# A change to a kernel

A Trainium2 kernel in raw Bass. Each change is traced through the code before it is run; then its result is given, and at the end why.

## The inputs

From the reference program:

~~~python
kernel_name = 'mk_recurrent_d1_jaxref_r8_7c90e2'
_drawn_inputs = setup_inputs
def setup_inputs(seed: int=0):
    np.random.seed(seed)
    _w = jnp.asarray
    def _L0_attn_setup():
        import jax, jax.numpy as jnp
        import numpy as np
        D_MODEL = 256
        NUM_HEADS = 16
        HEAD_DIM = D_MODEL // NUM_HEADS
        SCALE = HEAD_DIM ** (-0.5)
        ALPHA = 1.0
        key = jax.random.key(seed)
        ks = jax.random.split(key, 9)
        B, T = (2, 256)
        s = 0.02
        w = lambda k: jax.random.normal(k, (D_MODEL, D_MODEL), jnp.float32) * s
        b = lambda k: jax.random.normal(k, (D_MODEL,), jnp.float32) * s
        return {'x': jax.random.normal(ks[0], (B, T, D_MODEL), jnp.float32), 'q_w': w(ks[1]), 'q_b': b(ks[2]), 'k_w': w(ks[3]), 'k_b': b(ks[4]), 'v_w': w(ks[5]), 'v_b': b(ks[6]), 'o_w': w(ks[7]), 'o_b': b(ks[8])}
    _L0_attn_in = _L0_attn_setup()
    def _L0_ffn_setup():
        import jax, jax.numpy as jnp
        import numpy as np
        NUM_EXPERTS = 8
        HIDDEN = 256
        INTER = 256
        TOP_K = 2
        key = jax.random.key(seed)
        ks = jax.random.split(key, 7)
        hidden_states = jax.random.normal(ks[0], (4, 256, HIDDEN), dtype=jnp.float32)
        gate_w = jax.random.normal(ks[1], (HIDDEN, NUM_EXPERTS), dtype=jnp.float32) * 0.02
        fc1_w = jax.random.normal(ks[2], (NUM_EXPERTS, HIDDEN, INTER), dtype=jnp.float32) * 0.02
        fc1_b = jnp.zeros((NUM_EXPERTS, INTER), dtype=jnp.float32)
        fc2_w = jax.random.normal(ks[3], (NUM_EXPERTS, INTER, HIDDEN), dtype=jnp.float32) * 0.02
        fc2_b = jnp.zeros((NUM_EXPERTS, HIDDEN), dtype=jnp.float32)
        alpha = jax.random.normal(ks[4], (NUM_EXPERTS,), dtype=jnp.float32)
        return {'hidden_states': hidden_states, 'gate_w': gate_w, 'fc1_w': fc1_w, 'fc1_b': fc1_b, 'fc2_w': fc2_w, 'fc2_b': fc2_b, 'alpha': alpha}
    _L0_ffn_in = _L0_ffn_setup()
    _d = {'L0_attn_x': _L0_attn_in['x'], 'L0_attn_q_w': _L0_attn_in['q_w'], 'L0_attn_q_b': _L0_attn_in['q_b'], 'L0_attn_k_w': _L0_attn_in['k_w'], 'L0_attn_k_b': _L0_attn_in['k_b'], 'L0_attn_v_w': _L0_attn_in['v_w'], 'L0_attn_v_b': _L0_attn_in['v_b'], 'L0_attn_o_w': _L0_attn_in['o_w'], 'L0_attn_o_b': _L0_attn_in['o_b'], 'L0_ffn_gate_w': _L0_ffn_in['gate_w'], 'L0_ffn_fc1_w': _L0_ffn_in['fc1_w'], 'L0_ffn_fc1_b': _L0_ffn_in['fc1_b'], 'L0_ffn_fc2_w': _L0_ffn_in['fc2_w'], 'L0_ffn_fc2_b': _L0_ffn_in['fc2_b'], 'L0_ffn_alpha': _L0_ffn_in['alpha']}
    _x0 = _d['L0_attn_x']
    _d['L0_attn_x'] = jax.random.normal(jax.random.fold_in(jax.random.key(seed), 1), (4, 1024, 256), dtype=_x0.dtype)
    del _x0
    return _d
def setup_inputs(seed=0):
    import zlib
    import numpy as np
    out = dict(_drawn_inputs(seed))
    spreads = {'L0_ffn_fc1_b': (0.0, 0.8), 'L0_ffn_fc2_b': (0.0, 0.8)}
    factors = {'L0_attn_q_w': 8.0,
     'L0_attn_q_b': 8.0,
     'L0_attn_k_w': 8.0,
     'L0_attn_k_b': 8.0,
     'L0_attn_v_w': 8.0,
     'L0_attn_v_b': 8.0,
     'L0_attn_o_w': 8.0,
     'L0_attn_o_b': 8.0,
     'L0_ffn_gate_w': 8.0,
     'L0_ffn_fc1_w': 8.0,
     'L0_ffn_fc2_w': 8.0,
     'L0_ffn_alpha': 8.0}
    for name, (base, spread) in spreads.items():
        noise = np.random.default_rng([zlib.crc32(name.encode()), seed]).standard_normal(out[name].shape)
        drawn = base * np.exp(spread * noise) if base else spread * noise
        out[name] = jnp.asarray(drawn.astype(out[name].dtype))
    for name, factor in factors.items():
        out[name] = (out[name] * factor).astype(out[name].dtype)
    return out
~~~

## The kernel

This version passes the check below. Parts that the changes do not touch are left out, as marked.

~~~python
import concourse.bass as bass
from concourse import mybir
from contextlib import ExitStack
fp32 = mybir.dt.float32
bf16 = mybir.dt.bfloat16
i32 = mybir.dt.int32
ALU = mybir.AluOpType
ACT = mybir.ActivationFunctionType
AX = mybir.AxisListType
P = 128
B, T, D = 4, 1024, 256
W = D + 1
H, HD = 16, 16
E = 8
KT = D // P
TB = T // P
NT = B * TB
HQ = 4
NQ = B * H // HQ
QF = HQ * HD
SCALE = HD ** -0.5
EPS = 1e-5
NEG = -3.0e38
BANK = 512
K_PART = (0, 0, 1, 1, 0, 2)
Q_PART = (0, 1, 0, 1, 2, 0)
NSPLIT = 3
DATA_ROWS = len(K_PART) * HD
DECAY_ROWS = (TB - 1) + 2
SCORE_ROWS = DATA_ROWS + DECAY_ROWS
ALL_ROWS = SCORE_ROWS + NSPLIT
PIECES = []
for ib in range(TB):
    width = P * (ib + 1)
    if width > BANK:
        PIECES += [(ib, 0, h, 1, BANK) for h in range(HQ)]
        width -= BANK
    PIECES += [(ib, P * (ib + 1) - width, h, BANK // width, width) for h in range(0, HQ, BANK // width)]
NP = len(PIECES)
TYPES = [[[(0, h, 0)] for h in range(HQ)]]
# ... lines 41 to 43 left out
NTY = len(TYPES)
UNITS = [(k, n, parts) for k, units in enumerate(TYPES) for n, parts in enumerate(units)]
NU = 2 * len(UNITS)
LAST_OF_TYPE = [2 * sum(len(u) for u in TYPES[:k + 1]) for k in range(NTY)]
SLOT = {(k, u): HQ * (k % 2) + ((u + 2) % HQ if k == 0 else u) for k, u, _ in UNITS}
NSLOT = 2 * HQ
ITEMS_AFTER = (2, 0, 0, 2, 1, 2, 0, 2, 1, 0, 1, 2, 1, 1, 1, 1, 0, 1, 1, 1, 1, 1, 1, 0, 2, 3, 1, 1, 1, 1, 1, 1, 1, 2, 2, 0)
BATCH_AFTER = (4, 11, 24, 25, 33)
LAST_BATCH_AFTER = (2, 12, 20, 28, NU - 1)
ITEMS_BEFORE_BATCH = (0, 1, 1, 2, 1)
BETWEEN_BATCHES = ((2, 5, 10), (17, 21, 27))
COUNTS_STEP = 22
MAXIMA_STEP = 26
PIECE_BANKS = SCORE_BANKS = 3
assert len(BATCH_AFTER) == len(ITEMS_BEFORE_BATCH) == NTY and len(ITEMS_AFTER) == NU
SHARES_STEP = 27
COUNTS_AT = 20
ROUTE_FROM = 3
EVACUATE = 5
AHEAD = 14
AHEAD_OF_MAXIMA = 4
PACE = 2
def masked_by_vector(piece):
    ib, lo, h, heads, width = PIECES[piece]
    return lo + width == P * (ib + 1)
def stream(ahead, more=2):
    items = [("piece", ahead, i) for i in range(AHEAD if ahead else 0, NP)]
    items += [("piece", ahead + 1, i) for i in range(AHEAD_OF_MAXIMA)] + [("maxima", ahead, 0)]
    items += [("piece", ahead + 1, i) for i in range(AHEAD_OF_MAXIMA, AHEAD)]
    return [item for item in items if item[1] <= more]
PRO = len(stream(0))
SKIP = 16
WIN = len(stream(1))
assert WIN % PIECE_BANKS == 0 and NU % SCORE_BANKS == 0 and WIN == sum(ITEMS_AFTER)
AUG = 3
ROUNDS = 4
FIRST_TAIL = 1 + AUG * ROUNDS
LAST_ITEM = PRO + 1 + WIN * (NQ - 2) + len(stream(1, more=1))
MOVE_FROM = 2
PADS_FROM = MOVE_FROM + 1
PADS_STEP = 31
SLOTS = (2 * B * T + E * (P - 1)) // P
CH = 4
EARLY = 2
INVERT_BESIDE = 12
SPLIT_BESIDE = 15
TURN_BIAS = 1
STEP = 2 * CH
MOVES = [NT * r // (FIRST_TAIL - MOVE_FROM) for r in range(FIRST_TAIL - MOVE_FROM + 1)]
assert max(b - a for a, b in zip(MOVES, MOVES[1:])) <= CH
PIECE = 2 * P
A_PIECES = KT * T // PIECE
NORMALISE_BESIDE = {tile + n: (b, n) for b, tile in ((1, 12), (2, 31), (3, 50)) for n in range(A_PIECES)}
X_PAIRS_BESIDE = range(25, SLOTS, 3)
CT = BANK // P
CHUNKS = 2
assert CHUNKS * CT == TB
PLAIN = 1
HALF = CT // 2
WARMING = 16
FIRST_BANK = (6, 3)
ZERO_TILES = E
KEY_WEIGHTS = ("wk", "kb")
WEIGHTS = ("wq", "qb", "wv", "gate")
CONSTS = ("idb", "mask", "maskT")
LATE_CONSTS = ("num", "before", "alpha", "wo", "ob", "vb")
NCONST = len(CONSTS) + len(LATE_CONSTS) + 2 * AUG
DEEP = 4
DEEP_Y = 8
PAIRS = TB // 2
assert DEEP == PAIRS
AHEAD_OF_PRODUCT = 2
def skewed(stages, begin):
    for n in range(begin, SLOTS):
        for what, ahead in stages:
            if 0 <= n + ahead < SLOTS:
                what(n + ahead, (n + ahead) % STEP)
def first_item(q):
    return PRO + WIN * q + (q > 0)
def items_of(q):
    items = stream(1, more=NQ - 1 - q)
    return items[:COUNTS_AT] + [("counts", 0, 0)] + items[COUNTS_AT:] if q == 0 else items
def items_at(i, n):
    steps = 8 * CHUNKS * (B - PLAIN)
    at = 8 * i + n
    count = lambda k: max(0, -(-(k - SKIP) * PRO // (steps - SKIP)))
    return count(at + 1) - count(at)
def is_last(q):
    return isinstance(q, int) and q == NQ - 1
def in_turn(ahead, what):
    for m in range(AHEAD_OF_PRODUCT):
        ahead(m)
    for m in range(NT // 2):
        what(m)
        if m + AHEAD_OF_PRODUCT < NT // 2:
            ahead(m + AHEAD_OF_PRODUCT)
def attention_moe_kernel(nc, x, wqT, wkT, wvT, woT, qb, kb, vb, ob, gate, w1, b1, w2, b2, alpha,
# ... lines 141 to 144 left out
    with ctx:
        def sb(name, shape, dt=fp32):
            return ctx.enter_context(nc.sbuf_tensor(name, shape, dt))
        def sem(name):
            return ctx.enter_context(nc.semaphore(name))
        k_parts = nc.dram_tensor("k_parts", [NSPLIT, NQ * QF, T], bf16).ap()
        q_parts = nc.dram_tensor("q_parts", [NSPLIT, NQ * QF, T], bf16).ap()
        xn_dram = nc.dram_tensor("xn_dram", [B * T, D], fp32).ap()
        a_dram = nc.dram_tensor("a_dram", [B * D, T], fp32).ap()
        sum_dram = nc.dram_tensor("sum_dram", [NQ * HQ, T], fp32).ap()
        inv_dram = nc.dram_tensor("inv_dram", [NQ * HQ, T], fp32).ap()
        xs_dram = nc.dram_tensor("xs_dram", [(SLOTS + E) * P, W], fp32).ap()
        y_dram = nc.dram_tensor("y_dram", [2 * B * T + 2 * E * P, D], fp32).ap()
# ... lines 158 to 161 left out
        wq_sb = sb("wq_sb", [P, KT, D])
# ... lines 163 to 168 left out
        vb_sb = sb("vb_sb", [P, D])
        ob_sb = sb("ob_sb", [P, D])
        w1_sb = sb("w1_sb", [P, E * KT, D])
        w2_sb = sb("w2_sb", [P, E * KT, D])
        alpha_sb = sb("alpha_sb", [P, E])
        num_sb = sb("num_sb", [P, numbers.shape[1]])
        idf = sb("idf", [P, P])
        idb = sb("idb", [P, P], bf16)
        maskT_sb = sb("maskT_sb", [P, P], bf16)
        before_sb = sb("before_sb", [P, 2 * P], bf16)
        v_all = sb("v_all", [P, NQ, TB, QF])
        logits = sb("logits", [P, NT, E])
        weight = sb("weight", [P, NT, 2])
        slot = sb("slot", [P, NT, 2], i32)
        tile_expert = sb("tile_expert", [P, SLOTS], i32)
        y_row_of = sb("y_row_of", [P, SLOTS], i32)
        y_row = sb("y_row", [P, NT, 2], i32)
        blank = sb("blank", [P, W + P // 2])
        zeros = blank[:, 1:W]
        wide_mask = blank[:, :].bitcast(bf16)
        mask_sb = wide_mask[:, 2 * W:2 * W + P]
        pad_slot = sb("pad_slot", [P, E], i32)
        spare_f = sb("spare_f", [P, E, 2])
        spare = sb("spare", [P, E, 2], i32)
        ARENA = 16 * 1024 + CH
        arena = sb("arena", [P, ARENA])
        at = [0]
        def cut(cols, dt=fp32):
            words = cols if dt == fp32 else cols // 2
            a = arena[:, at[0]:at[0] + words]
            at[0] += words
            assert at[0] <= ARENA
            return a if dt == fp32 else a.bitcast(dt)
        def cut_parts():
            return [cut(NSPLIT * BANK, bf16).rearrange("p (s t) -> p s t", s=NSPLIT) for _ in range(4)]
        parts = [cut_parts()]
        xnT = [cut(KT * BANK).rearrange("p (k t) -> p k t", k=KT) for _ in range(CHUNKS)]
        last_parts = at[0]
        parts += [cut_parts()]
        after_probs = at[0]
        xb = [cut(CT * D).rearrange("p (t d) -> p t d", d=D) for _ in range(CHUNKS)]
        xnb = [cut(CT * D).rearrange("p (t d) -> p t d", d=D) for _ in range(CHUNKS)]
        whole = [[cut(BANK) for _ in range(4)] for _ in range(CHUNKS)]
        at[0] = ARENA - 2 * E * D
        gat = [cut(NT * E).rearrange("p (t e) -> p t e", e=E) for _ in range(6)]
# ... lines 214 to 250 left out
        def cut_pairs(n):
            return [cut(4 * D).rearrange("p (t k d) -> p t k d", t=2, k=2) for _ in range(n)]
# ... lines 253 to 276 left out
        std = sb("std", [P, CT])
        rstd = sb("rstd", [P, CHUNKS, CT])
        shift = sb("shift", [P, CHUNKS, CT])
        ps = ctx.enter_context(nc.psum_tensor("ps", [P, 8 * BANK], fp32))
        def bank(n, k=1):
            return ps[:, n * BANK:(n + k) * BANK]
        def piece_bank(base, i):
            return bank(((base if isinstance(base, int) else PRO) + i) % PIECE_BANKS)
        def score_bank(q, i):
            return bank(i % 6) if is_last(q) else bank(PIECE_BANKS + i % SCORE_BANKS)
        ident_in = sem("ident_in"); key_in = sem("key_in"); x_half = [sem(f"x_half{n}") for n in range(2)]; xn_half = sem("xn_half"); weights_in = sem("weights_in"); consts_in = sem("consts_in")
        bias_ready = sem("bias_ready"); wk_scaled = sem("wk_scaled")
        x_in = [sem(f"x_in{c}") for c in range(CHUNKS)]; rstd_ready = sem("rstd_ready")
        var_ready = sem("var_ready"); std_ready = sem("std_ready"); xn_ready = sem("xn_ready")
        xn_out = [sem(f"xn_out{c}") for c in range(CHUNKS)]
        xpose_done = sem("xpose_done"); xT_ready = sem("xT_ready")
        proj_done = sem("proj_done"); first_done = sem("first_done"); proj_out = sem("proj_out"); split_done = sem("split_done")
        parts_out = [sem(f"parts_out{c}") for c in range(CHUNKS)]
        v_done = sem("v_done"); v_out = sem("v_out")
        ln_step = sem("ln_step"); split_step = sem("split_step"); gate_step = sem("gate_step")
        m_step = sem("m_step")
        passed = sem("passed")
        gap_ready = sem("gap_ready"); gexp_ready = sem("gexp_ready")
        picked = sem("picked"); counts_out = sem("counts_out"); shares_ready = sem("shares_ready")
        route_step = sem("route_step"); summed = sem("summed"); bases_ready = sem("bases_ready"); routed = sem("routed")
        zeros_set = sem("zeros_set"); pads_ready = sem("pads_ready"); xs_zero = sem("xs_zero")
        rows_ready = sem("rows_ready"); x_moved = sem("x_moved"); scattered = sem("scattered")
        row_taken = sem("row_taken")
        moe_w_in = sem("moe_w_in")
        ones_set = sem("ones_set"); vq_ready = sem("vq_ready")
        aug_in = [sem(f"aug_in{n}") for n in range(AUG)]
        piece_done = sem("piece_done"); piece_used = sem("piece_used")
        m_split = sem("m_split"); mT_ready = sem("mT_ready"); m_in = sem("m_in")
        s_done = sem("s_done"); exp_done = sem("exp_done")
        pv_done = sem("pv_done"); o_out = sem("o_out")
        o_stored = sem("o_stored"); sums_in = sem("sums_in"); inverse_ready = sem("inverse_ready")
        inverse_out = sem("inverse_out"); inverse_in = sem("inverse_in"); a_normed = sem("a_normed")
        xg_in = [sem(f"xg_in{n}") for n in range(CH)]
        t1_done = sem("t1_done"); xgT_out = sem("xgT_out"); l1_done = sem("l1_done"); h_out = sem("h_out")
        g_done = sem("g_done"); w1_ready = sem("w1_ready"); l2_done = sem("l2_done")
        y_out = sem("y_out"); y_stored = [sem(f"y_stored{n}") for n in range(STEP)]
        x_all_in = sem("x_all_in"); a_in = [sem(f"a_in{b}") for b in range(B)]
        ya_in = [sem(f"ya_in{n}") for n in range(DEEP_Y)]
# ... lines 320 to 322 left out
        SIDES = [(side, m) for side in range(2) for m in range(KT)]
# ... lines 324 to 334 left out
        def spread(ap, n):
            return bass.AP(ap.tensor, ap.offset, [list(x) for x in ap.ap] + [[0, n]])
        def over(ap, n):
            return bass.AP(ap.tensor, ap.offset, [list(ap.ap[0]), [0, n]] + [list(x) for x in ap.ap[1:]])
        def many_zeros(n):
            return bass.AP(zeros.tensor, zeros.offset, [list(zeros.ap[0]), [0, n], [1, D]])
        best, first, second, gap, gexp, where, norm, low = col
        block = ctx.enter_context(nc.Block())
        @block.sync
        def _(sp):
# ... lines 345 to 348 left out
            def load_x_chunk(b, c):
                sp.dma_start(xb[c], x_t[:, bass.ds(TB * b + CT * c, CT), :]).then_inc(x_in[c], 16)
# ... lines 351 to 367 left out
            def store_normalised(i, b, c):
                sp.wait_ge(xn_ready, i + 1)
                sp.wait_ge(xn_half, 1)
                sp.dma_start(xn_t[:, bass.ds(TB * b + CT * c, CT), :], xnb[c]).then_inc(xn_out[c], 16)
            def chunk(b, c, more):
# ... lines 373 to 375 left out
                for n, (side, m) in enumerate(SIDES):
                    sp.wait_ge(split_done, 4 * i + n + 9)
                    dst = (k_parts, q_parts)[side]
                    sp.dma_start(dst[:, bass.ds(b * D + m * P, P), c * BANK:(c + 1) * BANK].rearrange("s p t -> p s t"),
                                 parts[c][n]).then_inc(parts_out[c], 16)
                    if b == PLAIN and c == 0 and n < 2:
# ... lines 382 to 402 left out
            def load_rows(q, n, g):
                rows = slice(HD * (g // 2), HD * (g // 2 + 1))
                aug, src, part = ((k_aug, k_parts, K_PART), (q_aug, q_parts, Q_PART))[g % 2]
                sp.dma_start(aug[n][rows, :, :],
                             src[part[g // 2], bass.ts(q, QF), :].rearrange("(h d) t -> d h t", d=HD)
                             ).then_inc(aug_in[n], 16)
            def load_maxima(q, n):
                sp.wait_ge(mT_ready, q + 1)
                for s in range(NSPLIT):
                    dst = k_aug[n][SCORE_ROWS + s:SCORE_ROWS + s + 1, :, :]
                    rows = mT[s * TB * HQ:(s + 1) * TB * HQ, :]
                    sp.dma_start(dst.rearrange("o h (t i) -> o (h t) i", t=TB), rows).then_inc(m_in, 16)
            def store_head(q, h):
                sp.wait_ge(o_out, q + 2)
                row = 2 * HD * h
                sp.dma_start(a_dram[bass.ds(QF * q + HD * h, HD), :], oT[row:row + HD, :]).then_inc(o_stored, 16)
                sp.dma_start(sum_dram[bass.ds(HQ * q + h, 1), :].rearrange("o (s w) -> o s w", s=HD),
                             oT[row + HD:row + HD + 1, :].rearrange("o (s w) -> o s w", s=HD)
                             ).then_inc(o_stored, 16)
            def store_quad(q):
                for h in range(HQ):
                    store_head(q, h)
            def of_batches(heads, lo, hi):
                return heads[B * HQ * lo:B * HQ * hi, :].rearrange("(b r) (s w) -> (r s) b w", r=B * HQ, w=P)
            def load_sums(lo, hi):
                sp.wait_ge(o_stored, 16 * 2 * HQ * (HQ * hi + 1))
                sp.dma_start(sums[:, lo:hi, :], of_batches(sum_dram, lo, hi)).then_inc(sums_in, 16)
            def store_inverses(n, lo, hi):
                sp.wait_ge(inverse_ready, hi)
                sp.dma_start(of_batches(inv_dram, lo, hi), sums[:, lo:hi, :]).then_inc(inverse_out, 16)
            def load_inverses(n, b, first, count):
                sp.wait_ge(inverse_out, 16 * n + 16)
                if b > 0:
                    sp.wait_ge(a_normed, b)
                per = P // HD
                for g in range(first, first + count):
                    row = inv_dram[KT * per * b + g:KT * per * b + g + 1, :]
                    sp.dma_start(inverse[HD * g:HD * (g + 1), :, :],
                                 bass.AP(row.tensor, row.offset, [[0, HD], [per * T, KT], [1, T]])
                                 ).then_inc(inverse_in, 16)
            def load_a(b):
                sp.dma_start(a_all[:, b, :, :], a_f[:, b, :, :]).then_inc(a_in[b], 16)
# ... lines 445 to 452 left out
            def window(q, n, also=lambda: None):
                if 0 < q < NQ - 2:
                    for g in range(2 * len(K_PART)):
                        sp.wait_ge(s_done, NU * q + 1 + PACE * g // 2)
                        load_rows(q + 2, (n + 2) % AUG, g)
                if q > 0:
                    store_quad(q - 1)
                also()
                if q + 1 < NQ:
                    load_maxima(q + 1, (n + 1) % AUG)
# ... lines 463 to 483 left out
            def load_tile(n, j):
                sp.wait_ge(t1_done, n + 1)
                if n >= CH:
                    sp.wait_ge(row_taken, n - CH + 1)
                sp.dma_start(x_move[:, j, :], xs_dram[bass.ts(n, P), :]).then_inc(xg_in[j], 16)
# ... lines 489 to 495 left out
            def load_x_pair(m):
                sp.dma_start(x_all[:, bass.ts(m, 2), :], x_t[:, bass.ts(m, 2), :]).then_inc(x_all_in, 16)
# ... lines 498 to 519 left out
                    if n == X_PAIRS_BESIDE[0]:
                        sp.wait_ge(s_done, NU * NQ + 1)
                    load_x_pair(next(pairs))
            def load_y(m, j):
                sp.dma_start(ya[j].rearrange("p t k d -> p t (k d)"), y_t[:, 2 * m:2 * m + 2, :]).then_inc(ya_in[j], 16)
            for j in range(STEP):
                sp.wait_ge(y_stored[j], 16 * len(range(j, SLOTS, STEP)))
            sp.wait_ge(a_normed, B)
            for j in range(DEEP_Y):
                load_y(j, j)
            sp.wait_ge(x_all_in, 16 * NT // 2)
            for m in range(NT // 2):
                if m + DEEP_Y < NT // 2:
                    sp.wait_ge(gsum_done, m + 1)
                    load_y(m + DEEP_Y, m % DEEP_Y)
                sp.wait_ge(fin_done, m + 1)
                sp.dma_start(out_t[:, 2 * m:2 * m + 2, :], x_all[:, 2 * m:2 * m + 2, :]).then_inc(stored, 16)
            sp.wait_ge(stored, 16 * NT // 2)
        @block.gpsimd
        def _(pool):
            pool.sem_inc(split_done, 8)
            nc.gpsimd.memset(zeros, 0.0).then_inc(zeros_set, 1)
            for n in range(AUG):
                nc.gpsimd.memset(v_q[n][:, :, :, HD:2 * HD], 1.0).then_inc(ones_set, 1)
            def chunk(b, c):
                i = CHUNKS * b + c
                for n in range(4):
                    pool.wait_ge(split_step, 4 * i + n + 1)
                    nc.gpsimd.tensor_tensor(parts[c][n][:, 2, :], whole[c][n], parts[c][n][:, 1, :],
                                            ALU.subtract).then_inc(split_done, 1)
            with pool.Fori(0, B) as b:
                for c in range(CHUNKS):
                    chunk(b, c)
            def take_v(q, n):
                nc.gpsimd.tensor_copy(v_q[n][:, :, :, 0:HD],
                                      v_all[:, q, :, :].rearrange("p t (h d) -> p t h d", d=HD)
                                      ).then_inc(vq_ready, 1)
            def next_v(q, n):
                pool.wait_ge(pv_done, NTY * q + 3)
                take_v(q + 1, (n + 1) % AUG)
            pool.wait_ge(v_out, NT)
            take_v(0, 0)
            pool.wait_ge(consts_in, 16 * NCONST)
            nc.gpsimd.tensor_copy(y_row[:, :, :], y_row_f.rearrange("p (t k) -> p t k", k=2)).then_inc(rows_ready, 1)
            nc.gpsimd.tensor_scalar(spare_f[:, :, :], y_row_f[:, 0:2 * E].rearrange("p (t k) -> p t k", k=2),
                                    float(2 * B * T), None, ALU.add).then_inc(zeros_set, 1)
            pool.wait_ge(zeros_set, 2)
            nc.gpsimd.tensor_copy(spare[:, :, :], spare_f[:, :, :]).then_inc(zeros_set, 1)
            pool.wait_ge(zeros_set, 3)
            pool.dma_start(xs_t[:, SLOTS - ZERO_TILES:SLOTS, 1:W], many_zeros(ZERO_TILES)).then_inc(xs_zero, 16)
            pool.dma_start(xs_t[:, SLOTS - ZERO_TILES:SLOTS, 0:1], spare[:, :, 0:1].bitcast(fp32),
                           allow_slow_non_contiguous=True).then_inc(xs_zero, 16)
            step = [0]
            def after(ins):
                step[0] += 1
                ins.then_inc(route_step, 1)
                pool.wait_ge(route_step, step[0])
            def total(dst, src):
                n = src.shape[-1]
                while n > 2:
                    half = (n + 1) // 2
                    after(nc.gpsimd.tensor_tensor(src[:, :, 0:n - half], src[:, :, 0:n - half], src[:, :, half:n],
                                                  ALU.add))
                    n = half
                after(nc.gpsimd.tensor_tensor(dst, src[:, :, 0], src[:, :, 1], ALU.add))
            pool.wait_ge(counts_out, 1)
            after(nc.gpsimd.tensor_copy(gat[4], of_tile))
            src, dst, by = gat[4], upto_tile, 1
            while by < NT:
                nc.gpsimd.tensor_copy(dst[:, 0:by, :], src[:, 0:by, :])
                after(nc.gpsimd.tensor_tensor(dst[:, by:, :], src[:, by:, :], src[:, 0:NT - by, :], ALU.add))
                src, dst, by = dst, src, 2 * by
            assert src is upto_tile
# ... lines 593 to 595 left out
            for k, share in ((0, first), (1, low)):
                after(nc.gpsimd.tensor_tensor(gat[0], gat[1 + 2 * k], over(alpha_sb[:, :], NT), ALU.mult))
                total(where, gat[0])
                after(nc.gpsimd.tensor_tensor(weight[:, :, k], where, share, ALU.mult))
            after(nc.gpsimd.tensor_tensor(dst, src, of_tile, ALU.subtract))
            after(nc.gpsimd.tensor_tensor(dst, dst, ahead_in, ALU.add))
            pool.wait_ge(bases_ready, 1)
            after(nc.gpsimd.tensor_tensor(dst, dst, over(base, NT), ALU.add))
            for k in range(2):
                after(nc.gpsimd.tensor_tensor(gat[0], gat[1 + 2 * k], dst, ALU.mult))
                total(slot_f[:, :, k], gat[0])
            after(nc.gpsimd.tensor_copy(slot[:, :, :], slot_f))
            pool.sem_inc(routed, 1)
            next_v(1, 1)
            def clear_pads(e, q):
                pool.wait_ge(pads_ready, 1)
                pool.wait_ge(xs_zero, 32 + 16 * e)
                nc.gpsimd.tensor_copy(blank[:, 0:1].bitcast(i32), spare[:, e, 1:2]).then_inc(zeros_set, 1)
                pool.wait_ge(zeros_set, 4 + e)
                pool.wait_ge(exp_done, NU * q + PADS_STEP + SCORE_BANKS + 1)
                nc.gpsimd.indirect_dma_start(
                    out=xs_dram, in_=blank[:, 0:W], in_offset=None,
                    out_offset=bass.IndirectOffsetOnAxis(ap=pad_slot[:, e:e + 1], axis=0)).then_inc(xs_zero, 16)
            def normalise(b, n):
                if n == 0:
                    pool.wait_ge(inverse_in, 16 * P // HD * (b + 1))
                    pool.wait_ge(a_in[b], 16)
                k, cols = n * PIECE // T, slice(n * PIECE % T, n * PIECE % T + PIECE)
                ins = nc.gpsimd.tensor_tensor(a_all[:, b, k, cols], a_all[:, b, k, cols], inverse[:, k, cols], ALU.mult)
                if n == A_PIECES - 1:
                    ins.then_inc(a_normed, 1)
# ... lines 627 to 663 left out
        def _(act):
# ... lines 665 to 668 left out
            def roots(i):
                act.wait_ge(var_ready, i + 1)
                nc.scalar.activation(std[:, :], veps[:, :], ACT.Sqrt).then_inc(std_ready, 1)
            def take_transposed(i, c, k):
                act.wait_ge(xpose_done, 2 * i + k + 3)
                nc.scalar.activation(xnT[c][:, k, :], bank(6), ACT.Copy).then_inc(xT_ready, 1)
            def normalise(i, b, c):
                act.wait_ge(rstd_ready, i + 1)
                if i > 0:
                    act.wait_ge(xpose_done, 2 * i)
                act.wait_ge(xn_out[c], 16 * b + 16)
                for t in range(HALF if i == 0 else CT):
                    ins = nc.scalar.activation(xnb[c][:, t, :], xb[c][:, t, :], ACT.Identity,
                                               bias=shift[:, c, t:t + 1], scale=rstd[:, c, t:t + 1])
                ins.then_inc(xn_ready, 1)
            def second_part(i, n):
                act.wait_ge(proj_out, 4 * i + n + 3)
                nc.scalar.activation(parts[i % CHUNKS][n][:, 1, :], whole[i % CHUNKS][n], ACT.Copy).then_inc(split_step, 1)
            def take_values(i, b, c, t):
                act.wait_ge(v_done, 4 * i + t + 1)
                nc.scalar.activation(v_all[:, bass.ts(b, HQ), CT * c + t, :],
                                     bank(7)[:, 0:D].rearrange("p (g f) -> p g f", f=QF), ACT.Copy)
                nc.scalar.activation(logits[:, TB * b + CT * c + t, :], bank(7)[:, D:D + E], ACT.Copy).then_inc(v_out, 1)
            def chunk(b, c, more):
                i = CHUNKS * b + c
# ... lines 694 to 724 left out
            def evacuate(q):
                act.wait_ge(o_stored, 16 * 2 * HQ * (q + 1))
                act.wait_ge(pv_done, NTY * q + NTY + 3)
                nc.scalar.activation(oT, bank(6, 2), ACT.Copy).then_inc(o_out, 1)
            def window(q, first=False):
                for i in range(NU):
# ... lines 731 to 751 left out
            def x_evacuate(n, j):
                act.wait_ge(t1_done, n + 1 + CH)
                nc.scalar.activation(xgT[j % CH], bank(j % 2)[:, 0:D], ACT.Copy).then_inc(xgT_out, 1)
            def gelu(n, j):
                act.wait_ge(h_out, n + 3)
                nc.scalar.activation(hid[j % CH], hid[j % CH], ACT.Gelu).then_inc(g_done, 1)
            def take_weights(n, j):
                e = act.value_load(tile_expert[0:1, bass.ds(n, 1)], min_val=0, max_val=E - 1)
                act.wait_ge(w1_ready, n)
                act.wait_ge(l1_done, n - 1)
                nc.scalar.activation(w1_now[j % 2], w1_sb[:, bass.ds(e * KT, KT), :], ACT.Copy).then_inc(w1_ready, 1)
# ... lines 763 to 771 left out
            def scale_first(m):
                j = m % DEEP
                act.wait_ge(ya_in[m % DEEP_Y], 16 * (m // DEEP_Y) + 16)
                if m >= DEEP:
                    act.wait_ge(sg_done, m - DEEP + 1)
                for i in range(2):
                    ins = nc.scalar.activation(gsum[j][:, i * D:(i + 1) * D], ya[m % DEEP_Y][:, i, 0, :], ACT.Identity,
                                               scale=weight[:, 2 * m + i, 0:1])
                ins.then_inc(y_scaled, 1)
            def silu(m):
                act.wait_ge(gsum_done, m + 1)
                nc.scalar.activation(gsum[m % DEEP], gsum[m % DEEP], ACT.Silu).then_inc(silu_done, 1)
            in_turn(scale_first, silu)
        @block.vector
        def _(dve):
# ... lines 787 to 805 left out
            def inverse_roots(i, c):
                dve.wait_ge(std_ready, i + 1)
                nc.vector.reciprocal(rstd[:, c, :], std[:, :]).then_inc(ln_step, 1)
                dve.wait_ge(ln_step, 3 * i + 3)
                nc.vector.scalar_tensor_tensor(shift[:, c, :], mv[:, c, :, 0], -1.0, rstd[:, c, :],
                                               ALU.mult, ALU.mult).then_inc(rstd_ready, 1)
            def rest(i, c, n):
                side, m = SIDES[n]
                dve.wait_ge(first_done, 4 * i + n + 1)
                dve.wait_ge(split_done, 4 * i + n + 1)
                nc.vector.scalar_tensor_tensor(whole[c][n], bank(4 + n % 2), (kbs_sb, qb_sb)[side][:, m:m + 1],
                                               parts[c][n][:, 0, :], ALU.add, ALU.subtract).then_inc(proj_out, 1)
            def chunk(b, c, more, item=lambda n: None):
                i = CHUNKS * b + c
                for n in range(4):
                    item(2 * n)
                    rest(i, c, n)
                    item(2 * n + 1)
                    if n == 1 and more > 1:
                        statistics(i + 2, b + 1, c)
                    if n == 3 and more > 1:
                        inverse_roots(i + 2, c)
# ... lines 828 to 847 left out
            def split_maxima(q, s):
                dve.wait_ge(piece_used, s + PIECE_BANKS + 1)
                nc.vector.tensor_copy(mparts[0], mxa[:, :, 0:TB]).then_inc(m_step, 1)
                dve.wait_ge(m_step, 3 * q + 1)
                nc.vector.tensor_tensor(mrest[:, :, :], mxa[:, :, 0:TB], mparts[0], ALU.subtract).then_inc(m_step, 1)
                dve.wait_ge(m_step, 3 * q + 2)
                nc.vector.tensor_copy(mparts[1], mrest[:, :, :]).then_inc(m_step, 1)
                dve.wait_ge(m_step, 3 * q + 3)
                nc.vector.tensor_tensor(mparts[2], mrest[:, :, :], mparts[1], ALU.subtract).then_inc(m_split, 1)
            def take_maxima(q, s, banks):
                dve.wait_ge(piece_done, s + 1)
                if not isinstance(q, int) or q > 0:
                    dve.wait_ge(m_in, 48 * q)
                nc.vector.tensor_copy(mT[:, :], banks.bitcast(bf16)[0:NSPLIT * TB * HQ, 0:P]).then_inc(mT_ready, 1)
                dve.wait_ge(mT_ready, q + 1)
                dve.sem_inc(piece_used, 1)
            def invert_sums(b):
                nc.vector.reciprocal(sums[:, b, :], sums[:, b, :]).then_inc(inverse_ready, 1)
            def take_counts(s, banks):
                dve.wait_ge(piece_done, s + 1)
                nc.vector.tensor_copy(counts.rearrange("p h t e -> p (h t e)"), banks).then_inc(counts_out, 1)
                dve.wait_ge(counts_out, 1)
                dve.sem_inc(piece_used, 1)
# ... lines 871 to 893 left out
            dve.wait_ge(xpose_done, 4)
            nc.vector.tensor_copy(xnT[0][:, 1, :], bank(FIRST_BANK[1])).then_inc(xT_ready, 1)
            statistics(1, 0, 1)
            inverse_roots(1, 1)
# ... lines 898 to 903 left out
            def next_items(i):
                def after_step(n):
                    for _ in range(items_at(i, n)):
                        s, item = next(ahead_of_windows)
                        follow_item(0, 0, s, item)
                return after_step
# ... lines 910 to 913 left out
            def after(ins):
                step[0] += 1
                ins.then_inc(gate_step, 1)
            def settled():
                dve.wait_ge(gate_step, step[0])
# ... lines 919 to 935 left out
            def choose_experts():
                dve.wait_ge(v_out, NT)
                dve.wait_ge(split_done, 4 * CHUNKS * B + 8)
                yield from choose(logits[:, :, :], best, gat[1])
                after(nc.vector.scalar_tensor_tensor(gat[2], gat[1], NEG, logits[:, :, :], ALU.mult, ALU.add))
                yield
                settled()
                yield from choose(gat[2], second, gat[3])
                nc.vector.tensor_tensor(gap, second, best, ALU.subtract).then_inc(gap_ready, 1)
                nc.vector.tensor_tensor(picked_b[:, :, :], gat[1], gat[3], ALU.add).then_inc(picked, 1)
# ... lines 946 to 1007 left out
            def follow(q, beside=iter(()), begin=0, every=1):
                for i, item in enumerate(items_of(q)):
                    if i >= begin and (i - begin) % every == 0:
                        next(beside, None)
                    follow_item(q, first_item(q), i, item)
# ... lines 1013 to 1017 left out
            def evacuate(q):
                dve.wait_ge(o_stored, 16 * 2 * HQ * (q + 1))
                dve.wait_ge(pv_done, NTY * q + NTY + 3)
                nc.vector.tensor_copy(oT, bank(6, 2)).then_inc(o_out, 1)
            evacuate(NQ - 2)
            dve.wait_ge(sums_in, 16)
            for b in range(B - 1):
                invert_sums(b)
            def take_first_weights(n):
                e = dve.value_load(tile_expert[0:1, bass.ds(n, 1)], min_val=0, max_val=E - 1)
                nc.vector.tensor_copy(w1_now[n], w1_sb[:, bass.ds(e * KT, KT), :]).then_inc(w1_ready, 1)
            def x_evacuate_first(n):
                dve.wait_ge(t1_done, n + 1 + CH)
                nc.vector.tensor_copy(xgT[n], bank(n)[:, 0:D]).then_inc(xgT_out, 1)
            dve.wait_ge(moe_w_in, 16 * 2 * AUG * ROUNDS)
            dve.wait_ge(pv_done, NTY * (NQ - 1) + 3 + 3)
# ... lines 1034 to 1038 left out
            def take_row(n, j):
                dve.wait_ge(xg_in[j % CH], 16 * (n // CH) + 16)
                nc.vector.tensor_copy(y_row_of[:, bass.ds(n, 1)], x_move[:, j % CH, 0:1].bitcast(i32)).then_inc(row_taken, 1)
            def h_evacuate(n, j):
                e = dve.value_load(tile_expert[0:1, bass.ds(n, 1)], min_val=0, max_val=E - 1)
                dve.wait_ge(l1_done, n + 1)
                nc.vector.tensor_tensor(hid[j % CH], bank(2 + j % 2)[:, 0:D], b1_sb[:, e, :], ALU.add).then_inc(h_out, 1)
            def split_output_bias():
                dve.wait_ge(o_stored, 16 * 2 * HQ * (NQ + 1))
                dve.wait_ge(vb_done, 1)
                nc.vector.tensor_tensor(ob_sb[:, :], ob_sb[:, :], bank(5)[:, 0:D], ALU.add).then_inc(ob_step, 1)
                yield
                nc.vector.memset(ob_rows, 0.0).then_inc(ob_step, 1)
# ... lines 1052 to 1069 left out
            def y_evacuate(n, j):
# ... lines 1071 to 1073 left out
                if n == TURN_BIAS + 2:
                    dve.wait_ge(vb_turned, 1)
                    nc.vector.tensor_copy(vb_wide, bank(4)[:, 0:D]).then_inc(vb_out, 1)
                e = dve.value_load(tile_expert[0:1, bass.ds(n, 1)], min_val=0, max_val=E - 1)
                dve.wait_ge(l2_done, n + 1)
                if n >= STEP:
                    dve.wait_ge(y_stored[j % STEP], 16 * (n // STEP))
                nc.vector.tensor_tensor(ysb[j % STEP], bank(6 + j % 2)[:, 0:D], b2_sb[:, e, :], ALU.add).then_inc(y_out, 1)
                if n >= SPLIT_BESIDE:
                    next(splitting, None)
# ... lines 1084 to 1087 left out
            def add_second(m):
                j = m % DEEP
                dve.wait_ge(y_scaled, m + 1)
                for i in range(2):
                    part = gsum[j][:, i * D:(i + 1) * D]
                    ins = nc.vector.scalar_tensor_tensor(part, ya[m % DEEP_Y][:, i, 1, :], weight[:, 2 * m + i, 1:2],
                                                         part, ALU.mult, ALU.add)
                ins.then_inc(gsum_done, 1)
            def product(m):
                j = m % DEEP
                dve.wait_ge(s_proj, m + 1)
                dve.wait_ge(silu_done, m + 1)
                if m >= DEEP:
                    dve.wait_ge(fin_done, m - DEEP + 1)
                nc.vector.tensor_tensor(so[j], bank(j), gsum[j], ALU.mult).then_inc(sg_done, 1)
            def add_input(m):
                tokens = x_all[:, 2 * m:2 * m + 2, :]
                dve.wait_ge(sg_done, m + 1)
                nc.vector.tensor_tensor(tokens, tokens, so[m % DEEP].rearrange("p (t d) -> p t d", d=D),
                                        ALU.add).then_inc(fin_done, 1)
# ... lines 1108 to 1110 left out
            for m in range(NT // 2):
# ... lines 1112 to 1114 left out
                add_input(m)
        @block.tensor
        def _(pe):
            pe.sem_inc(xpose_done, 2)
# ... lines 1119 to 1121 left out
            def transposes(i, c, k):
                if i > 0:
                    pe.wait_ge(xT_ready, 2 * i + k)
                else:
                    pe.wait_ge(xn_half, 1)
                pe.wait_ge(xn_ready, i + 1)
                for t in range(CT):
                    ins = nc.tensor.transpose(bank(6 if i > 0 else FIRST_BANK[k])[:, t * P:(t + 1) * P], xnb[c][:, t, k * P:(k + 1) * P], idf[:, :])
                ins.then_inc(xpose_done, 1)
            def project(i, c, n):
                side, m = SIDES[n]
                pe.wait_ge(xT_ready, 2 * i + 2)
                pe.wait_ge(proj_out, 4 * i + n + 1)
                for k in range(KT):
                    ins = nc.tensor.matmul(bank(4 + n % 2), (wk_sb, wq_sb)[side][:, k, m * P:(m + 1) * P],
                                           xnT[c][:, k, :], start=(k == 0), stop=(k == KT - 1))
                ins.then_inc(proj_done, 1)
            def values(i, c, t):
                pe.wait_ge(v_out, 4 * i + t)
                for k in range(KT):
                    ins = nc.tensor.matmul(bank(7)[:, 0:D + E], xnT[c][:, k, t * P:(t + 1) * P], wvg_sb[:, k, :],
                                           start=(k == 0), stop=(k == KT - 1))
                ins.then_inc(v_done, 1)
            def chunk(b, c, more=B * CHUNKS, item=lambda n: None):
                i = CHUNKS * b + c
                for n in range(4):
                    project(i, c, n)
                    item(2 * n)
                    if n == 2 and more > 0:
                        transposes(i + 1, 1 - c, 0)
                    values(i, c, n)
                    item(2 * n + 1)
                    if n == 2 and more > 0:
                        transposes(i + 1, 1 - c, 1)
            pe.wait_ge(zeros_set, 1)
            for _ in range(WARMING):
                nc.tensor.matmul(bank(0), zeros[:, 0:P // 2].bitcast(bf16), zeros.bitcast(bf16), start=True, stop=True)
            pe.wait_ge(ident_in, 16)
            for k in range(KT):
                transposes(0, 0, k)
            pe.wait_ge(weights_in, 16 * len(WEIGHTS))
            pe.wait_ge(wk_scaled, 1)
            for b in range(PLAIN):
                for c in range(CHUNKS):
                    chunk(b, c, (B - b) * CHUNKS - c - 1)
            def send_piece(n, s, banks, piece):
                ib, lo, h0, heads, width = PIECES[piece]
                pe.wait_ge(piece_used, s + 1)
                for h in range(heads):
                    out_ = banks[:, h * width:(h + 1) * width]
                    diagonal = lo + width == P * (ib + 1) and not masked_by_vector(piece)
                    ins = nc.tensor.matmul(out_, k_aug[n][0:SCORE_ROWS, h0 + h, ib * P:(ib + 1) * P],
                                           q_aug[n][0:SCORE_ROWS, h0 + h, lo:lo + width], start=True, stop=not diagonal)
                    if diagonal:
                        ins = nc.tensor.matmul(out_[:, width - P:], idb[:, :], mask_sb, start=False, stop=True)
                ins.then_inc(piece_done, 1)
            def send_maxima(q, s, banks):
                pe.wait_ge(m_split, q + 1)
                pe.wait_ge(piece_used, s + 1)
                nc.tensor.transpose(banks.bitcast(bf16)[0:NSPLIT * TB * HQ, 0:P], msplit[:, :],
                                    idb[:, :]).then_inc(piece_done, 1)
            def send_counts(s, banks):
                pe.wait_ge(picked, 1)
                pe.wait_ge(piece_used, s + 1)
                for h in range(2):
                    ins = nc.tensor.matmul(banks[:, h * NT * E:(h + 1) * NT * E], before_sb[:, h * P:(h + 1) * P],
                                           picked_b[:, :, :].rearrange("p t e -> p (t e)"), start=True, stop=True)
                ins.then_inc(piece_done, 1)
            def send(q, n, s, banks, item):
                what, d, piece = item
                if what == "maxima":
                    send_maxima(q + d, s, banks)
                elif what == "counts":
                    send_counts(s, banks)
                else:
                    if piece == 0:
                        pe.wait_ge(aug_in[(n + d) % AUG], 192 * ((q + d) // AUG) + 192)
                    send_piece((n + d) % AUG, s, banks, piece)
            def half_unit(q, n, i):
                k, u, unit = UNITS[i // 2]
                begin, end = i % 2 * BANK, (i % 2 + 1) * BANK
                if q == 0 and i in (1, 2):
                    pe.wait_ge(proj_out, 4 * CHUNKS * B + i)
# ... lines 1205 to 1210 left out
                for jb, h, col0 in unit:
# ... lines 1212 to 1215 left out
                    i0 = P * jb + lo - col0
                    ins = nc.tensor.matmul(out_, q_aug[n][0:ALL_ROWS, h, jb * P:(jb + 1) * P],
                                           k_aug[n][0:ALL_ROWS, h, i0:i0 + hi - lo], start=True, stop=lo > col0)
                    if lo == col0:
                        ins = nc.tensor.matmul(out_[:, 0:P], idb[:, :], maskT_sb[:, :], start=False, stop=True)
                ins.then_inc(s_done, 1)
            def group_outputs(n, k, jb, c):
                lo, hi = max(P * jb, c * BANK), (c + 1) * BANK
                last = jb == (TB // 2 - 1 if c == 0 else TB // 2)
                for u, unit in enumerate(TYPES[k]):
                    for part, h, col0 in unit:
                        if part == jb:
                            at_ = col0 + lo - P * jb
                            ins = nc.tensor.matmul(ps[2 * HD * h:2 * HD * (h + 1), 6 * BANK + lo:6 * BANK + hi],
                                                   v_q[n][:, jb, h, :], probs[SLOT[k, u]][:, at_:at_ + hi - lo],
                                                   start=(jb == 0), stop=last)
                return ins
            def send_batch(q, n, k):
                if k == 0:
                    pe.wait_ge(vq_ready, q + 1)
                    pe.wait_ge(o_out, q + 1)
                pe.wait_ge(exp_done, NU * q + LAST_OF_TYPE[k] + SCORE_BANKS)
                for jb in sorted({part[0] for unit in TYPES[k] for part in unit}):
                    for c in range(2):
                        if P * jb < (c + 1) * BANK:
                            ins = group_outputs(n, k, jb, c)
                ins.then_inc(pv_done, 1)
            def window(q, n, base, items, first=False):
                sent = 0
                def send_items(count):
                    nonlocal sent
                    for _ in range(count):
                        held = q == NQ - 2 and i < MAXIMA_STEP and sent < len(items) and items[sent][0] == "maxima"
                        if sent < len(items) and not held:
                            send(q, n, base + sent, piece_bank(base, sent), items[sent])
                            sent += 1
# ... lines 1252 to 1268 left out
            def next_items(i):
                def after_step(n):
                    for _ in range(items_at(i, n)):
                        s, item = next(ahead_of_windows)
                        send(0, 0, s, piece_bank(s, 0), item)
                return after_step
# ... lines 1275 to 1280 left out
            def x_transpose(n, j):
                pe.wait_ge(xg_in[j % CH], 16 * (n // CH) + 16)
                for k in range(KT):
                    ins = nc.tensor.transpose(bank(j % 2)[:, k * P:(k + 1) * P], xg[j % CH][:, k * P:(k + 1) * P],
                                              idf[:, :])
                ins.then_inc(t1_done, 1)
            chosen = {}
            def second_expert(n, j):
                chosen[2] = pe.value_load(tile_expert[0:1, bass.ds(n, 1)], min_val=0, max_val=E - 1)
            def hidden(n, j):
                pe.wait_ge(xgT_out, n + 3)
                pe.wait_ge(w1_ready, n + 1)
                pe.wait_ge(h_out, n + 1)
                for m in range(KT):
                    for k in range(KT):
                        ins = nc.tensor.matmul(bank(2 + j % 2)[:, m * P:(m + 1) * P],
                                               w1_now[j % 2][:, k, m * P:(m + 1) * P], xgT[j % CH][:, k * P:(k + 1) * P],
                                               start=(k == 0), stop=(k == KT - 1))
                ins.then_inc(l1_done, 1)
# ... lines 1300 to 1343 left out
def kernel(**inputs):
    import numpy as np
    import concourse.bacc as bacc
    from concourse.bass_utils import run_bass_kernel_spmd
    def rows(n, m):
        return np.ascontiguousarray(np.broadcast_to(n, (m,) + n.shape))
    def block_(name):
        return np.asarray(inputs[name])
# ... lines 1352 to 1363 left out
    y_rows = 2 * (P * np.repeat(np.arange(NT), 2)[None] + row) + np.tile(np.arange(2), NT)[None]
# ... lines 1365 to 1394 left out
    for name, a in args.items():
        a = np.ascontiguousarray(a)
        arrays[f"in_{name}"] = a
        aps.append(nc.dram_tensor(f"in_{name}", a.shape, mybir.dt.from_np(a.dtype), kind="ExternalInput").ap())
    out = nc.dram_tensor("out", (B, T, D), fp32, kind="ExternalOutput").ap()
# ... lines 1400 to 1403 left out
~~~

## The check

Each version is built for the chip and then run in the instruction-level simulator with its race detector on. The run must end, and the outputs must be finite and agree with the reference within bounds. A version can fail by a data race, a semaphore race, a deadlock, NaN or inf, wrong values, a read of memory that it has not written, or a refusal by the build. The simulator fills memory that was never written with NaN and refuses most reads of bytes that still belong to an earlier tile.

## Change 1, to the kernel above

~~~diff
--- before.py
+++ after.py
@@ -4,6 +4,7 @@
 fp32 = mybir.dt.float32
 bf16 = mybir.dt.bfloat16
 i32 = mybir.dt.int32
+f32r = mybir.dt.float32r
 ALU = mybir.AluOpType
 ACT = mybir.ActivationFunctionType
 AX = mybir.AxisListType
@@ -101,6 +102,7 @@
 PLAIN = 1
 HALF = CT // 2
 WARMING = 16
+WARM_PAIRS, WARM_ROWS, HALF_ROWS, WARM_AT = 6, 59, 64, 16384
 FIRST_BANK = (6, 3)
 ZERO_TILES = E
 KEY_WEIGHTS = ("wk", "kb")
@@ -187,6 +189,7 @@
         zeros = blank[:, 1:W]
         wide_mask = blank[:, :].bitcast(bf16)
         mask_sb = wide_mask[:, 2 * W:2 * W + P]
+        warm = nc.alloc_sbuf_tensor_at("warm", [P, BANK], f32r, offset=WARM_AT)
         pad_slot = sb("pad_slot", [P, E], i32)
         spare_f = sb("spare_f", [P, E, 2])
         spare = sb("spare", [P, E, 2], i32)
@@ -295,7 +298,7 @@
         v_done = sem("v_done"); v_out = sem("v_out")
         ln_step = sem("ln_step"); split_step = sem("split_step"); gate_step = sem("gate_step")
         m_step = sem("m_step")
-        passed = sem("passed")
+        passed = sem("passed"); warm_set = sem("warm_set")
         gap_ready = sem("gap_ready"); gexp_ready = sem("gexp_ready")
         picked = sem("picked"); counts_out = sem("counts_out"); shares_ready = sem("shares_ready")
         route_step = sem("route_step"); summed = sem("summed"); bases_ready = sem("bases_ready"); routed = sem("routed")
@@ -538,6 +541,7 @@
         @block.gpsimd
         def _(pool):
             pool.sem_inc(split_done, 8)
+            nc.gpsimd.memset(warm[:, :].bitcast(fp32), 0.0).then_inc(warm_set, 1)
             nc.gpsimd.memset(zeros, 0.0).then_inc(zeros_set, 1)
             for n in range(AUG):
                 nc.gpsimd.memset(v_q[n][:, :, :, HD:2 * HD], 1.0).then_inc(ones_set, 1)
@@ -1154,8 +1158,18 @@
                     if n == 2 and more > 0:
                         transposes(i + 1, 1 - c, 1)
             pe.wait_ge(zeros_set, 1)
+            pe.wait_ge(warm_set, 1)
             for _ in range(WARMING):
                 nc.tensor.matmul(bank(0), zeros[:, 0:P // 2].bitcast(bf16), zeros.bitcast(bf16), start=True, stop=True)
+            for n in range(2 * WARM_PAIRS):
+                rows = slice(n % 2 * HALF_ROWS, n % 2 * HALF_ROWS + WARM_ROWS)
+                nc.tensor.matmul(bank(n % 2), warm[rows, 0:P], warm[rows, :], start=True, stop=True)
+            for n in range(WARM_PAIRS):
+                nc.tensor.matmul(bank(0), warm[0:WARM_ROWS, 0:P], warm[0:WARM_ROWS, :], start=True, stop=True)
+            for n in range(2 * WARM_PAIRS):
+                rows = slice(n % 2 * HALF_ROWS, n % 2 * HALF_ROWS + HALF_ROWS)
+                nc.tensor.matmul(bank(n % 2)[:, 0:HALF_ROWS], zeros[rows, 0:P // 2].bitcast(bf16),
+                                 zeros[rows, 0:HALF_ROWS // 2].bitcast(bf16), start=True, stop=True)
             pe.wait_ge(ident_in, 16)
             for k in range(KT):
                 transposes(0, 0, k)
~~~

### Trace

1. Hunks in order.
   - Hunk 1 adds the name `f32r`.
   - Hunk 2 adds `WARM_PAIRS, WARM_ROWS, HALF_ROWS, WARM_AT = 6, 59, 64, 16384`.
   - Hunk 3 adds `warm`, `[P, BANK]` of f32r, 512 x 4 = 2048 bytes per partition, placed at byte 16384 by `alloc_sbuf_tensor_at` and not by the `sb` helper.
   - Hunk 4 adds the semaphore `warm_set`.
   - Hunk 5 puts a gpsimd memset of `warm` ahead of the memset of `zeros`.
   - Hunk 6 adds a wait on `warm_set` ahead of the old warming loop, then 12 + 6 + 12 matmuls on PSUM banks 0 and 1, between that loop and `pe.wait_ge(ident_in, 16)`.

2. Is the f32r operand legal? `warm[rows, 0:P]` is stationary with 59 rows and 128 columns; `warm[rows, :]` is moving with 59 rows and 512 columns. Both have one dtype. The output is 128 partitions x 512 fp32, exactly one 2 KiB bank. The row starts are 0 and 64, both allowed row-tile starts, and rows 64 to 122 stay inside 128. The language lets matmul load f32r weights itself. The memset writes through `.bitcast(fp32)`, the same four-byte width. Whether the builder demands that a producer of f32r data write it as f32r is not stated by the Trainium skill. The stored value is 0.0, exact in either reading. Legal as far as the stated rules reach; that builder check stays open.

3. Who writes `warm` before PE reads it? `nc.gpsimd.memset(warm[:, :].bitcast(fp32), 0.0).then_inc(warm_set, 1)` covers all 128 partitions and 512 columns. PE executes `pe.wait_ge(warm_set, 1)` before its first read at n = 0. The one printed increment of `warm_set` is that memset, attached to the producing instruction, so no other increment meets the wait. The memset waits for nothing, hence no deadlock.

4. Does the new memset disturb `zeros_set`? The memset of `zeros` keeps its own increment and PE keeps `pe.wait_ge(zeros_set, 1)`. The other printed increments of `zeros_set` come much later on the same engine, after `pool.wait_ge(consts_in, ...)`, and the waits for 2, 3 and 4 + e count the same events as before. The meaning of each value is unchanged.

5. Whose bytes lie at 16384 to 18431? The `sb` tensors are stacked in order. Lines 158 to 161 and 163 to 168 are left out, so the total before `w1_sb` cannot be formed exactly. Printed: `wq_sb` is 2 x 256 x 4 = 2048 bytes, `vb_sb` and `ob_sb` 1024 each, then `w1_sb` is 16 x 256 x 4 = 16384 bytes. If the stack begins at byte 0 and `w1_sb` begins anywhere between 2048 and 16384, `warm` is wholly inside `w1_sb`. The hidden tensors evidently include a key weight, a value-and-gate weight of 2 x 264 x 4 = 2112 bytes (`wvg_sb` is read with `D + E` columns), an output weight and small biases; some 10 KiB in all would be plausible. Then `w1_sb` would run from about 10 KiB to 26 KiB. The Trainium skill takes 16 KiB of scratch off the partition but does not say at which end. A stack starting above that scratch would put `warm` on an early tensor instead. This is the risky access.

6. Suppose the alias is `w1_sb`. Is its load ordered after PE's reads of `warm`? Its DMAs count on `moe_w_in`, awaited as `16 * 2 * AUG * ROUNDS` = 384, that is 24 loads. `FIRST_TAIL = 1 + AUG * ROUNDS` = 13 names twelve windows between 1 and 12, two loads for each, and windows work behind `s_done` waits such as `sp.wait_ge(s_done, NU * q + 1 + PACE * g // 2)`. The issuing lines are in the part left out after `window`, so the exact guard is not visible. A load behind any value of `s_done` that PE's score matmuls raise comes after all warm matmuls: the skill says matmuls start and complete in program order. The memset is earlier still, since PE waited for it. That chain orders the write-after-write and write-after-read. Readers of `w1_sb` wait on `moe_w_in`, as `dve.wait_ge(moe_w_in, 16 * 2 * AUG * ROUNDS)` shows, so they see weights and not zeros.

7. First new loop, PSUM. n = 0: rows 0 to 58, bank 0. n = 1: rows 64 to 122, bank 1. n = 2: rows 0 to 58, bank 0. n = 11: rows 64 to 122, bank 1. Can two row tiles meet in one bank, which the skill says software must prevent? The bank is chosen by n % 2 and so is the row tile, so bank 0 belongs to the lower rows and bank 1 to the upper. The preceding `WARMING` matmul uses all 128 rows on bank 0, overlapping the lower row groups, so it cannot run beside n = 0 as an independent tile.

8. Second loop: six matmuls, all rows 0 to 58 on bank 0. The neighbour before is n = 11 on bank 1 and the last bank 0 writer is n = 10, the same row tile. It closes on the bank numbers.

9. Third loop: n = 0 uses `zeros[0:64, 0:64].bitcast(bf16)`, 128 columns stationary, and `zeros[0:64, 0:32].bitcast(bf16)`, 64 columns moving; output `bank(0)[:, 0:64]`. n = 1 uses partitions 64 to 127 into bank 1, n = 11 likewise. Shapes agree: K = 64, M = 128, N = 64. Bank 1's earlier writer had rows 64 to 122, the same 64-row tile.

10. Is `zeros` changed while read? It is `blank[:, 1:W]`. `mask_sb` starts at bf16 column 2 * W = 514, fp32 column 257, just past `zeros`. The pad copy writes `blank[:, 0:1]`, outside it. No printed line rewrites the region.

11. Banks 0 and 1 against other engines: the first phase uses `FIRST_BANK = (6, 3)`, banks 4 and 5 for projections, 7 for values. Pieces use 0 to 2, and their matmuls start with `start=True` on PE itself, later in order, with VectorE behind `piece_done`. The warm results are zeros that nobody reads. Stale bits in bank 1 are cleared by the first piece's `start=True`; the transposed maxima overwrite. Lines 871 to 893 on the vector engine are hidden and are not guessed at.

12. Transposes follow at `ident_in`, into banks 6 and 3, different banks from the last warm matmuls. One extra semaphore against the 256 on the core, of which some are reserved, is small, and the printed declarations come to under that. The fixed-address tensor asks for no new stack space if overlaps are allowed; whether the builder rejects an overlap is not stated.

13. Weighing. Nothing certain fails in the printed lines: ordering, shapes, banks and values all close. The riskiest new access is the memset of `warm` at byte 16384 over another tensor. If that tensor is `w1_sb`, PE's `pe.wait_ge(warm_set, 1)` and the late loads counted on `moe_w_in` cover it. The remaining dangers are a different stack base, making a race with an early weight load, and a builder refusal of the f32r operand or overlap. The forecast is a pass, with those reserves.

Verdict before the run: it passes the check (chance of passing: 70 in 100).

### Result

The version failed with a data race.

~~~text
RaceCondition: Single-core race (core 0)
WRITE(wq_sb) without proper synchronization with prior op READ(warm_49) which is PE instruction #17, but this WRITE is only synchronized with PE instructions through #0. The current op is SDMA packets on HWDGE queue of SP (qSPDynamicHW) engines 0,1,2,3,4,5,6,7,8,9,10,11,12,13,14,15 (#5 on engine 0).
Prior Instruction I-10780 :  PE Matmult out=[dt.float32@ps_set:[[4096, 128], [1, 512]]] in=[dt.float32r@warm_49_set:[[512, 59], [1, 512]], dt.float32r@warm_49_set:[[512, 59], [1, 128]]] start_tensor_calc=True stop_tensor_calc=True tile_size=(64, 128) tile_position=(0, 0) 
Current Instruction I-64 :  SP DMACopy out=[dt.float32@wq_sb_set:[[512, 128], [256, 2], [1, 256]]] in=[dt.float32@in_wqT_set:[[256, 128], [32768, 2], [1, 256]]] queue=qSPDynamicHW mode=Copy oob_is_err=True cce_op=AluOpType.bypass single_packet=False ant_dge_precooked=True  update:S[weights_in]+=16
~~~

## Trying a fix

Step 5 names this danger, an early tensor under byte 16384: `wq_sb`, loaded by SP's I-64, which PE's read I-10780 of `warm_49` does not order. `warm` needs bytes rewritten only after PE; `v_all[:, 0, :, :]` has 512 columns, first written behind `v_done`.

~~~diff
--- before.py
+++ after.py
@@ -103,5 +103,5 @@
 HALF = CT // 2
 WARMING = 16
-WARM_PAIRS, WARM_ROWS, HALF_ROWS, WARM_AT = 6, 59, 64, 16384
+WARM_PAIRS, WARM_ROWS, HALF_ROWS = 6, 59, 64
 FIRST_BANK = (6, 3)
 ZERO_TILES = E
@@ -190,5 +190,5 @@
         wide_mask = blank[:, :].bitcast(bf16)
         mask_sb = wide_mask[:, 2 * W:2 * W + P]
-        warm = nc.alloc_sbuf_tensor_at("warm", [P, BANK], f32r, offset=WARM_AT)
+        warm = v_all[:, 0, :, :].rearrange("p t f -> p (t f)").bitcast(f32r)
         pad_slot = sb("pad_slot", [P, E], i32)
         spare_f = sb("spare_f", [P, E, 2])
~~~

ScalarE's `take_values` waits for `v_done`, raised by PE's later matmuls, so its writes of `v_all` follow the memset and every warm read. All columns are rewritten before `take_v` reads them behind `v_out`. No space is added, and no weight load touches these bytes. The risk is the builder's treatment of an f32r view on an fp32 tensor, or another fault that the first hid; both look smaller than the closed race. Chance of passing: 84 in 100.

The patched version was refused by the build.

~~~text
DOES NOT COMPILE: [INTERNAL_ERROR] [NCC_INLA001] Unhandled exception with message: === BIR verification failed ===
Reason: Instruction output is consumed by FP32r matmult I-10779 but is not rounded to FP32r
Instruction: I-1770
Opcode: TensorTensor
Instruction Source: (TensorTensor: I-1770)Source Kernel "kernel:"File "kernel.py",line 628
Output index: 0
Argument AP:
Access Pattern: [[8192,128],[1,256]]
Offset: 0
Memory Location: {v_all}@SB<0,62208>(128x32768)#Internal DebugInfo: <v_all||[128, 16, 8, 64]>
[cut]
~~~

### A second try, on top of the first

The first patch fell short: its view makes `v_all` itself the f32r matmul's operand, so the build stops before the race check runs. The verifier names I-1770, a TensorTensor writing [1,256] at offset 0 of `v_all`; likely it is `normalise`, whose `a_all` then shares that memory. It demands rounding though this write comes long after warming. The fixed-address `warm` of change 1 had only its memset as writer and reached the simulator. The repair must restore that separate f32r tensor, over bytes whose first reuse follows PE. The message places `v_all` at byte 62208, and its 32768 bytes contain the 2048 of `warm`. The sizes printed above it fit a stack whose early `wq_sb` overlaps the 2048 bytes from 16384, so both offsets count alike. A new `sb` tensor would need space that cannot be totalled.

~~~diff
--- before.py
+++ after.py
@@ -103,5 +103,5 @@
 HALF = CT // 2
 WARMING = 16
-WARM_PAIRS, WARM_ROWS, HALF_ROWS = 6, 59, 64
+WARM_PAIRS, WARM_ROWS, HALF_ROWS, WARM_AT = 6, 59, 64, 62208
 FIRST_BANK = (6, 3)
 ZERO_TILES = E
@@ -190,5 +190,5 @@
         wide_mask = blank[:, :].bitcast(bf16)
         mask_sb = wide_mask[:, 2 * W:2 * W + P]
-        warm = v_all[:, 0, :, :].rearrange("p t f -> p (t f)").bitcast(f32r)
+        warm = nc.alloc_sbuf_tensor_at("warm", [P, BANK], f32r, offset=WARM_AT)
         pad_slot = sb("pad_slot", [P, E], i32)
         spare_f = sb("spare_f", [P, E, 2])
~~~

The separate tensor has no writer but its memset, the form the build accepted in change 1. At 62208 to 64255 it lies in the first group of `v_all`, whose first write by ScalarE waits for `v_done` behind all warm matmuls. The weights loaded early lie elsewhere. The risk is that the fixed number must match the stack's address of `v_all`, and that a later fault was hidden; `v_all` is allocated before `warm`, so its place should hold. Chance of passing: 87 in 100.

The patched version passed the check.

The run confirms that `warm` at byte 62208 passes the build and race check; the patched version was not run on a chip. The patch cures the race and keeps all the new matmuls and the overlap. It leaves the address a literal that nothing ties to `v_all`, so an assertion would be worth adding. That I-1770 is `normalise`, and the stack sum, were guesses at left-out lines, marked "likely" and "fit".

## Why change 1 failed

The deciding rule, that two accesses to the same bytes, of which at least one writes, need an ordering between them, is the message's; the Trainium skill also calls unsynchronised concurrent access a real hazard. PE's `pe.wait_ge(weights_in, 16 * len(WEIGHTS))` orders only later PE work behind the load, not the load behind earlier reads. Before the change no printed PE read touched those bytes ahead of that wait.

The second rule is the build's: it can refuse an output to the tensor that an FP32r matmul reads if that output is not rounded to FP32r, even one written long after the matmul. It raised this for a writer of `v_all`, but not for the memset of the separate tensor.

On a chip the reported read spoils only warm results, which no printed line reads. The new memset also shows no printed order against the same load; landing second, it would zero query weights. That outcome is not run.

The trace in hindsight. Step 5 raised the right question and left it open: "A stack starting above that scratch would put `warm` on an early tensor instead." Step 6 then traced only "Suppose the alias is `w1_sb`". Step 13 kept a race with an early weight load as a reserve, yet wrote "ordering, shapes, banks and values all close"; the ordering did not.

The open branch could have been followed. The 16 KiB scratch is exactly 16384 bytes, the new offset, and the first printed stack tensor is `wq_sb`. It likely belongs to the group `WEIGHTS`, for which PE waits only after the warm loops, so that load can run beside them. Between the warm reads and that wait PE raises only `xpose_done` in the printed lines, in `transposes(0, 0, k)`, and no printed SP line waits on it. The memset against the same load needed the same question.

Steps 2 and 12 left builder refusals open. The build accepted the separate f32r tensor and its overlap, in the failing version and in the patched version; the rounding check that step 2 left open refused only the view of `v_all`.

To carry over. When a change places a tensor at a fixed byte offset over an allocator's stack, test every plausible stack base, the one above the 16 KiB scratch included. For each possible owner, find the ordering that puts its first load or write after the new reads and writes, or that puts the new ones after the owner's last use; a reader's wait on the load does not give the first.
